# A change to a kernel

A Trainium2 kernel in Tile for eight cores. Each change is traced through the code before it is run; then its result is given, and at the end why.

## The inputs

From the reference program:

~~~python
kernel_name = 'mk_flamingo_gated_d2_seqx_r8_106057'
~~~

The reference program's inputs, by name, type and shape, before any split over the cores:

~~~text
x: bfloat16 [4, 256, 128]
ctx_768: bfloat16 [4, 512, 96]
g_xattn: bfloat16 [2]
g_ffn: bfloat16 [2]
L0_xattn_Wq: bfloat16 [128, 128]
L0_xattn_bq: bfloat16 [128]
L0_xattn_Wk: bfloat16 [96, 128]
L0_xattn_bk: bfloat16 [128]
L0_xattn_Wv: bfloat16 [96, 128]
L0_xattn_bv: bfloat16 [128]
L0_ffn_w_gate: bfloat16 [352, 128]
L0_ffn_w_up: bfloat16 [352, 128]
L0_ffn_w_down: bfloat16 [128, 352]
L1_xattn_Wq: bfloat16 [128, 128]
L1_xattn_bq: bfloat16 [128]
L1_xattn_Wk: bfloat16 [96, 128]
L1_xattn_bk: bfloat16 [128]
L1_xattn_Wv: bfloat16 [96, 128]
L1_xattn_bv: bfloat16 [128]
L1_xattn_W1: bfloat16 [128, 256]
L1_xattn_b1: bfloat16 [256]
L1_xattn_W2: bfloat16 [256, 128]
L1_xattn_b2: bfloat16 [128]
L1_ffn_Wr: bfloat16 [128, 8]
L1_ffn_W1: bfloat16 [8, 128, 512]
L1_ffn_b1: bfloat16 [8, 512]
L1_ffn_W2: bfloat16 [8, 512, 128]
L1_ffn_b2: bfloat16 [8, 128]
~~~

## The kernel

This version passes the check below. Lines that stand in the diff are not repeated here, as marked.

~~~python
import numpy as np
import concourse.tile as tile
from concourse import bass, mybir
F32 = mybir.dt.float32
BF16 = mybir.dt.bfloat16
I32 = mybir.dt.int32
U32 = mybir.dt.uint32
ALU = mybir.AluOpType
AF = mybir.ActivationFunctionType
AX = mybir.AxisListType
ET = mybir.EngineType
EPS = 1e-5
TIE = 1.0 - 2.0 ** -21
RND = 2.0 ** -22
FLOOR = 6e-12
LIMIT = 60.0
# ... lines 17 to 22 stand in the diff
        "ctx_768": (("core_a", "core_b"), None, None),
        "L0_ffn_w_gate": (CORES, None),
        "L0_ffn_w_up": (CORES, None),
        "L0_ffn_w_down": (CORES, None),
    }
def kernel(tc, ins, outs):
    nc = tc.nc
    with tc.sbuf_pool(name="sb", bufs=1) as sb, tc.manual_schedule():
        body(tc, nc, ins, outs[0], sb)
def body(tc, nc, ins, out, sb):
    v, s, g, pe, sy = nc.vector, nc.scalar, nc.gpsimd, nc.tensor, nc.sync
    group = [list(range(8))]
    def T(name, shape, dt=F32):
        return sb.tile(shape, dt, name=name)
    psum = {}
    def psum_pool(bufs):
        if psum:
            psum["cm"].__exit__(None, None, None)
        if bufs:
            psum["cm"] = tc.psum_pool(name="ps%d" % len(psum), bufs=bufs, reuse_waits="tile")
            psum["pool"] = psum["cm"].__enter__()
    def bank(name, dt=F32):
# ... lines 45 to 59 stand in the diff
    v.memset(ws[0:88, 128:176], 0.0)
    sy.dma_start(out=ws[0:44, 0:128], in_=ins["L0_ffn_w_gate"][:, :])
    sy.dma_start(out=ws[44:88, 0:128], in_=ins["L0_ffn_w_up"][:, :])
    sy.dma_start(out=ws[88:120, :], in_=ins["L0_ffn_w_down"].rearrange("r (h i) -> (r h) i", h=2))
    wv0 = T("wv0", [97, 128], BF16)
    sy.dma_start(out=wv0[0:96, :], in_=ins["L0_xattn_Wv"][:, :])
    sy.dma_start(out=wv0[96:97, :], in_=ins["L0_xattn_bv"][:].unsqueeze(0))
    gts = T("gts", [128, 4], BF16)
    sy.dma_start(out=gts[:, 0:2], in_=ins["g_xattn"][:].unsqueeze(0).broadcast_to([128, 2]))
    wk1 = T("wk1", [96, 128], BF16)
    sy.dma_start(out=wk1[:], in_=ins["L1_xattn_Wk"][:, :])
    wv1 = T("wv1", [97, 128], BF16)
    sy.dma_start(out=wv1[0:96, :], in_=ins["L1_xattn_Wv"][:, :])
    sy.dma_start(out=wv1[96:97, :], in_=ins["L1_xattn_bv"][:].unsqueeze(0))
    sy.dma_start(out=gts[:, 2:4], in_=ins["g_ffn"][:].unsqueeze(0).broadcast_to([128, 2]))
    wq1 = T("wq1", [128, 128], BF16)
    sy.dma_start(out=wq1[:], in_=ins["L1_xattn_Wq"][:, :])
    cols = T("cols", [128, 3], BF16)
    sy.dma_start(out=cols[:, 0:1], in_=ins["L1_xattn_bq"][:].unsqueeze(1))
    sy.dma_start(out=cols[:, 1:3], in_=ins["L1_xattn_b1"].rearrange("(j p) -> p j", p=128))
    b2b = T("b2b", [128, 128], BF16)
    sy.dma_start(out=b2b[:], in_=ins["L1_xattn_b2"][:].unsqueeze(0).broadcast_to([128, 128]))
    w11 = T("w11", [128, 256], BF16)
    sy.dma_start(out=w11[:], in_=ins["L1_xattn_W1"][:, :])
    w12 = T("w12", [128, 2, 272], BF16)
    sy.dma_start(out=w12[:, :, 0:128], in_=ins["L1_xattn_W2"].rearrange("(j p) d -> p j d", p=128))
    wr = T("wr", [128, 8], BF16)
    sy.dma_start(out=wr[:], in_=ins["L1_ffn_Wr"][:, :])
    mb1 = T("mb1", [128, 512], BF16)
    mb2 = T("mb2", [128, 128], BF16)
    v.memset(mb1[:], 0.0)
    v.memset(mb2[:], 0.0)
    sy.dma_start(out=mb1[0:8, :], in_=ins["L1_ffn_b1"][:, :])
    sy.dma_start(out=mb2[0:8, :], in_=ins["L1_ffn_b2"][:, :])
    onesf = T("onesf", [128, 128])
# ... lines 95 to 100 stand in the diff
    v.memset(mhalf[:], -0.5)
    stats = {}
    for nm in "abcd":
        st = stats[nm] = T("st" + nm, [128, 9])
        v.memset(st[:, 6:8], 0.0)
        v.memset(st[:, 8:9], 128 * EPS)
    pay = T("pay", [128, 120])
    wall = T("wall", [128, 8, 120])
    def wall_exchange():
        with tc.collective(replica_groups=group, shared_outs=[wall[:]], sems=1) as cc:
            (recv,) = cc.sems
            yield
            cc.remote_dma_broadcast_einops(wall[:], pay[:], remote_sem=recv, repeat="R p f -> S p R f")
            cc.wait_inc(recv, 16, acquire=[wall[:]])
        yield
    wx = wall_exchange()
    next(wx)
    identb = T("identb", [128, 128], BF16)
    g.affine_select(out=identb[:], in_=onesb[:], pattern=[[-1, 128]], compare_op=ALU.is_equal, fill=0.0, base=0, channel_multiplier=1)
    ident = T("ident", [128, 128])
    g.affine_select(out=ident[:], in_=onesf[:], pattern=[[-1, 128]], compare_op=ALU.is_equal, fill=0.0, base=0, channel_multiplier=1)
    ctxT = T("ctxT", [97, 512], BF16)
    v.memset(ctxT[96:97, :], 1.0)
    v0 = T("v0", [128, 4, 130])
    v.memset(v0[:, :, 128:130], 1.0)
    v.memset(pay[64:128, 88:120], 0.0)
    over = T("over", [128, 2], BF16)
    v.memset(over[:], 0.0)
    v1 = T("v1", [128, 4, 16, 9], BF16)
    v.memset(v1[:, :, :, 8:9], 1.0)
    iota8 = T("iota8", [128, 8], U32)
    for e in range(8):
        v.memset(iota8[:, e:e + 1], e)
    ohT = T("ohT", [128, 128], BF16)
    v.memset(ohT[:], 0.0)
# ... lines 136 to 142 stand in the diff
        v.bn_stats(out=st[:, 0:6], in_=xin)
        mv = T("mv" + nm + tag, [128, 2])
        v.bn_aggr(out=mv[:], in_=st[:])
        rstd = T("rstd" + nm + tag, [128, 1])
        g.tensor_tensor(out=rstd[:], in0=mv[:, 1:2], in1=mhalf[:], op=ALU.pow)
        return mv[:, 0:1], rstd[:]
    def transposed(xin, nm, dt=F32, eng=v):
        p = bank("pt" + nm, dt)
        pe.transpose(p[:, 0:128], xin, ident[:] if dt == F32 else identb[:])
# ... lines 152 to 158 stand in the diff
        bc = lambda t: t.unsqueeze(2).broadcast_to([P, nb, 16])
        am = T("am" + nm, [P, nb])
        v.tensor_reduce(out=am[:], in_=red, axis=AX.X, op=ALU.max, apply_absolute_value=True)
        yield "am"
        rc = T("rc" + nm, [P, nb])
        sneg = T("sneg" + nm, [P, nb], dt)
        if floor:
# ... lines 166 to 172 stand in the diff
        xn = T("fx" + nm, [P, n])
        v.scalar_tensor_tensor(out=w3(xn[:]), in0=src, scalar=6 * TIE / (1.0 if rstd is None else FLOOR), in1=bc(rc[:]), op0=ALU.mult, op1=ALU.mult)
        xs = T("fs" + nm, [P, n])
        s.mul(xs[:], xn[:], RND)
        yield "fx"
        ex = T("fe" + nm, [P, n])
        v.tensor_scalar(out=ex[:].bitcast(I32), in0=xn[:].bitcast(I32), scalar1=0x7F800000, scalar2=0x400000, op0=ALU.bitwise_and, op1=ALU.bitwise_or)
# ... lines 180 to 186 stand in the diff
        yield "ft"
        q = T("fq" + nm, [P, n], dt)
        v.scalar_tensor_tensor(out=q[:], in0=ex[:], scalar=1.5, in1=t[:], op0=ALU.max, op1=ALU.subtract)
        yield "fq"
        r = T("fr" + nm, [P, n], dt)
        eng.tensor_tensor(out=w3(r[:]), in0=w3(q[:]), in1=bc(sneg[:]), op=ALU.mult)
        yield r
    def until(gen, stop):
        for x in gen:
            if not isinstance(x, str) or x == stop:
                return x
# ... lines 198 to 213 stand in the diff
    xnT = transposed(xn[:], "a")
    pb = bank("pb")
# ... lines 216 to 221 stand in the diff
    with nc.allow_low_precision(reason="sums of one 1"):
        v.tensor_reduce(out=bones[:], in_=identb[:].rearrange("p (h d) -> p h d", d=8), axis=AX.X, op=ALU.add)
    pq = bank("pq")
    pe.matmul(pq[0:96, 0:128], a0[:], xnT[:], start=True, stop=True)
    qhi = T("qhi", [96, 128], BF16)
    v.tensor_scalar(out=qhi[:], in0=pq[0:96, 0:128], scalar1=bqk[:], scalar2=None, op0=ALU.add)
    qlo = T("qlo", [96, 128], BF16)
    v.scalar_tensor_tensor(out=qlo[:], in0=pq[0:96, 0:128], scalar=bqk[:], in1=qhi[:], op0=ALU.add, op1=ALU.subtract)
    ws3 = ws[:].rearrange("p (b k) -> p b k", k=16)
    qw = quant("w", 120, ws3, ws3, floor=True)
    tg = T("tg", [128, 4])
    p0 = T("p0", [128, 512])
    x1 = T("x1", [128, 128])
    x2 = T("x2", [128, 128])
    mx = T("mx", [128, 1])
    def scores0(safe):
        pst = bank("pst")
        if safe:
# ... lines 240 to 245 stand in the diff
            pe.matmul(pst[:, c * 128:(c + 1) * 128], onesb[:], dg[:], start=False, stop=True, skip_group_check=True)
# ... lines 247 to 252 stand in the diff
        rs = T("rs" + "s" * safe, [128, 1])
        v.reciprocal(rs[:], po[:, 128:129])
        v.scalar_tensor_tensor(out=x1[:], in0=po[:, 0:128], scalar=rs[:], in1=xb[:], op0=ALU.mult, op1=ALU.add)
    s.activation(tg[:, 0:2], gts[:, 0:2], AF.Tanh)
# ... lines 257 to 262 stand in the diff
    attend0(False)
    pwt = bank("pwt")
    pe.transpose(pwt[:, 0:120], wq[:, 0:128], ident[0:120, 0:120])
    pe.transpose(pwt[0:88, 120:240], wq[:, 0:88], ident[0:120, 0:120])
    pe.transpose(pwt[0:88, 240:360], wq[:, 88:176], ident[0:120, 0:120])
# ... lines 268 to 273 stand in the diff
    for d in (sy.dma_start(out=m1[:], in_=ins["L1_ffn_W1"].rearrange("e d f -> d e f")),
              sy.dma_start(out=m2[:], in_=ins["L1_ffn_W2"].rearrange("e (p c) d -> p e c d", c=4))):
        tc.add_manual_dep(d.ins, sent.ins.name, mybir.DependencyInfo(mybir.DependencyClass.Sync, mybir.DependencyReason.DATA), reason="leave the DMA engines to the exchange")
    wallb = wall[:].rearrange("p r f -> p (r f)").bitcast(BF16).rearrange("p (r f) -> p r f", r=8)
    km = T("km", [128, 4, 512], BF16)
    ksq = T("ksq", [128, 512], BF16)
    kn = T("kn", [16, 1])
    def context1():
        psc = bank("psc")
        pe.matmul(psc[:], qhi[:], ctxT[0:96, :], start=True, stop=False)
        pe.matmul(psc[:], qlo[:], ctxT[0:96, :], start=False, stop=True)
        pk = bank("pk")
        pe.matmul(pk[:], wk1[:], ctxT[0:96, :], start=True, stop=True)
        pv1 = bank("pv1")
# ... lines 288 to 310 stand in the diff
    cols1 = T("cols1", [128, 3])
    wm = T("wm", [128, 2])
    wrf = T("wrf", [128, 8])
    def ffn0(tag=""):
        mean, rstd = ln_stats(x1[:], "b", tag)
        xc = T("xc" + tag, [128, 128])
        v.tensor_scalar(out=xc[:], in0=x1[:], scalar1=mean, scalar2=None, op0=ALU.subtract)
        xc3 = xc[:].rearrange("p (b k) -> p b k", k=16)
# ... lines 319 to 344 stand in the diff
                pht = bank("pht%d%d" % (h, j), BF16)
# ... lines 346 to 373 stand in the diff
                pe.matmul(pf[:, 0:128].rearrange("p (r q) -> p r q", r=8), hTs[h][:, j * 128:(j + 1) * 128], w, start=(h == 0 and j == 0), stop=(h == 1 and j == 1))
        v.scalar_tensor_tensor(out=x2[:], in0=pf[:, 0:128], scalar=tg[:, 2:3], in1=x1[:], op0=ALU.mult, op1=ALU.add)
    ffn0()
    p1 = T("p1", [128, 16, 512], BF16)
    on = T("on", [128, 128], BF16)
    q1 = T("q1", [128, 128], BF16)
    def queries1(tag=""):
# ... lines 381 to 387 stand in the diff
    def at(hh):
        return hh if isinstance(hh, int) else bass.ds(hh, 1)
    def scores1(hh, gp, safe=None):
        pt = pair("pt1")
        for c in range(4):
            for i in range(2):
                gi = 2 * gp + i
                r = slice(gi * 32, gi * 32 + 32)
                o = pt[:, i, c * 128:(c + 1) * 128]
                pe.matmul(o, km[r, hh, c * 128:(c + 1) * 128], q1[r, :], start=True, stop=safe is None)
# ... lines 398 to 411 stand in the diff
        n = 3 if k == 0 else 1
        po4 = po.rearrange("p (a r d) -> p a r d", r=n, d=9)
        rc1 = T("rc1%d" % k, [128, 4, n])
        v.reciprocal(rc1[:], po4[:, :, :, 8])
        v.tensor_tensor(out=on[:].rearrange("p (a r d) -> p a r d", r=4, d=8)[:, :, r, :], in0=po4[:, :, :, 0:8], in1=rc1[:].unsqueeze(3).broadcast_to([128, 4, n, 8]), op=ALU.mult)
    x2b = T("x2b", [128, 128])
    x2c = T("x2c", [128, 128])
    x2r = T("x2r", [128, 8])
    def residual1(tag=""):
        v.scalar_tensor_tensor(out=x2b[:], in0=b2b[:], scalar=tg[:, 1:2], in1=x2[:], op0=ALU.mult, op1=ALU.add)
        stx = T("stx" + tag, [128, 6])
        v.bn_stats(out=stx[:], in_=x2b[:])
        mvx = T("mvx" + tag, [128, 2])
        v.bn_aggr(out=mvx[:], in_=stx[:])
        v.tensor_scalar(out=x2c[:], in0=x2b[:], scalar1=mvx[:, 0:1], scalar2=None, op0=ALU.subtract)
        yield
        x2cT = transposed(x2c[:], "x" + tag)
        yield
        pr = bank("pr")
        pe.matmul(pr[:, 0:8], x2cT[:], wrf[:], start=True, stop=True)
        v.tensor_copy(x2r[:], pr[:, 0:8])
        yield
    w12T = T("w12T", [128, 256], BF16)
    selB = T("selB", [128, 1])
    mbg = {k: T("mb1%s" % k, [128, 512], BF16) for k in ("B", 5, 6, 7)}
    flag = T("flag", [1, 1], I32)
    r1 = residual1()
    steps = [(hh, gp) for hh in range(4) for gp in range(2)]
    pts = {0: scores1(*steps[0])}
    for k, (hh, gp) in enumerate(steps):
        if k + 1 < 8:
            pts[k + 1] = scores1(*steps[k + 1])
        s.activation(p1[:, hh * 4 + 2 * gp:hh * 4 + 2 * gp + 2, :], pts[k][:], AF.Exp, scale=SC1)
# ... lines 445 to 453 stand in the diff
            qn = T("qn", [16, 1])
            v.tensor_reduce(out=qn[:], in_=pqn[0:16, 0:128], axis=AX.X, op=ALU.max)
# ... lines 456 to 462 stand in the diff
            pov = bank("pov")
            pe.matmul(pov[0:1, 0:1], over[:, 0:1], onesb[:, 0:1], start=True, stop=False)
            pe.matmul(pov[0:1, 0:1], over[:, 1:2], onesb[:, 0:1], start=False, stop=True)
# ... lines 466 to 485 stand in the diff
        attend0(True)
        ffn0("s")
        queries1("s")
        for _ in residual1("s"):
            pass
        selm = T("selm", [128, 4])
        v.tensor_reduce(out=selm[:], in_=ident[:].rearrange("p (j r) -> p r j", r=32)[:, 0:4, :], axis=AX.X, op=ALU.add)
        selb = T("selb", [128, 128], BF16)
        v.tensor_scalar(out=selb[:], in0=onesb[:], scalar1=selm[:, 0:1], scalar2=None, op0=ALU.mult)
        with tc.For_i(0, 4, 1) as hh:
            kmh = T("kmh", [128, 512], BF16)
            v.tensor_copy(kmh[:], km[:, bass.ds(hh, 1), :].rearrange("p o k -> p (o k)"))
            v1h = T("v1h", [128, 4, 4, 9], BF16)
            v.tensor_copy(v1h[:], v1v[:, :, :, bass.ds(hh, 1), :].rearrange("p c a o d -> p c a (o d)"))
            mxp = T("mxp", [128, 128], BF16)
            v.memset(mxp[:], 0.0)
            for gi in range(4):
                psx = bank("psx")
                r = slice(gi * 32, gi * 32 + 32)
                pe.matmul(psx[:], q1[r, :], kmh[r, :], start=True, stop=True)
                mt = T("mt%d" % gi, [128, 1])
                v.tensor_reduce(out=mt[:], in_=psx[:], axis=AX.X, op=ALU.max)
                v.tensor_scalar(out=mxp[:, gi * 32:gi * 32 + 1], in0=mt[:], scalar1=-1.0, scalar2=None, op0=ALU.mult)
            pm = bank("pm", BF16)
            pe.transpose(pm[:, 0:128], mxp[:], identb[:])
            nmx = T("nmx", [128, 128], BF16)
            v.tensor_copy(nmx[:], pm[:, 0:128])
            pos = bank("pos")
            for gp in range(2):
                pt = pair("pts")
                for c in range(4):
                    for i in range(2):
                        gi = 2 * gp + i
                        r = slice(gi * 32, gi * 32 + 32)
                        o = pt[:, i, c * 128:(c + 1) * 128]
                        pe.matmul(o, kmh[r, c * 128:(c + 1) * 128], q1[r, :], start=True, stop=False)
                        pe.matmul(o, selb[r, :], nmx[r, :], start=False, stop=True)
                s.activation(p1[:, 12 + 2 * gp:14 + 2 * gp, :], pt[:], AF.Exp, scale=SC1)
                for i in range(2):
                    a = 2 * gp + i
# ... lines 526 to 541 stand in the diff
        pe.matmul(py[:, 256:264], h1[:, j * 128:(j + 1) * 128], w12[:, j, 264:272], start=False, stop=(j == 1))
    x3c = T("x3c", [128, 128])
# ... lines 544 to 549 stand in the diff
    s.copy(x3Tb[:], ptr[:, 0:128])
    st = stats["d"]
    v.bn_stats(out=st[:, 0:6], in_=x3c[:])
    l8 = T("l8", [128, 8])
    v.max(out=l8[:], in_=lg[:])
    mv = T("mvd", [128, 2])
    v.bn_aggr(out=mv[:], in_=st[:])
    rstd = T("rstdd", [128, 1])
    g.tensor_tensor(out=rstd[:], in0=mv[:, 1:2], in1=mhalf[:], op=ALU.pow)
    li = T("li", [128, 8], U32)
    v.max_index(out=li[:], in_max=l8[:], in_values=lg[:])
    oh = T("oh", [128, 8], BF16)
# ... lines 562 to 589 stand in the diff
        pk3 = poh[k // 2][:].rearrange("p (e t) -> p e t", e=4)[:, 2 * (k % 2):2 * (k % 2) + 2, :]
        v.tensor_tensor(out=xm[:, 2 * k:2 * k + 2, :], in0=pk3, in1=x3Tb[:].unsqueeze(1).broadcast_to([128, 2, 128]), op=ALU.mult)
    ph = {k: bank("ph%s" % k) for k in ("B", 5, 6, 7)}
    def first(key, es_):
        for c in range(4):
            pe.matmul(ph[key][:, c * 128:(c + 1) * 128], mbg[key][:].rearrange("e (f c) -> e c f", c=4)[:, c, :], ohT[:, 0:128], start=(c == 0), stop=False, skip_group_check=True)
# ... lines 596 to 604 stand in the diff
    v.tensor_tensor(out=pgt[:], in0=pmx[:], in1=tg[:, 3:4], op=ALU.mult)
    hg = T("hg", [128, 4, 128], BF16)
    hm = T("hm", [128, 8, 4, 128], BF16)
    for j in range(2):
        s.activation(hg[:, 2 * j:2 * j + 2, :].rearrange("p c t -> p (c t)"), ph["B"][:, j * 256:(j + 1) * 256], AF.Gelu)
    for e in (5, 6, 7):
        s.activation(hm[:, e].rearrange("p c t -> p (c t)"), ph[e][:], AF.Gelu)
    pz = bank("pz")
    pe.matmul(pz[:, 0:128], ohT[:, 0:128], mb2[:], start=True, stop=False)
    for j in range(2):
        cs = slice(2 * j, 2 * j + 2)
        g.tensor_tensor(out=hm[:, 4, cs, :], in0=hg[:, cs, :], in1=ohb[:, 4, :].unsqueeze(1).broadcast_to([128, 2, 128]), op=ALU.mult)
# ... lines 617 to 622 stand in the diff
        for e in range(4):
            for c in (2 * j, 2 * j + 1):
                second(e, c)
        if j == 0:
            for c in range(4):
                second(5, c)
    for e in (6, 4, 7):
        for c in range(4):
            second(e, c)
    mine = T("mine", [128, 128], BF16)
    v.scalar_tensor_tensor(out=mine[:], in0=pz[:, 0:128], scalar=pgt[:], in1=x3[:], op0=ALU.mult, op1=ALU.add)
    every = T("every", [128, 1024], BF16)
    with tc.collective(replica_groups=group, shared_outs=[every[:]], sems=1) as cc:
        (recv,) = cc.sems
        cc.remote_dma_broadcast_einops(every[:], mine[:], remote_sem=recv, repeat="R (a b) f -> S (R a) (b f)", sizes={"a": 16})
# ... lines 638 to 640 stand in the diff
~~~

## The check

Each version is built for the chip and then run in the instruction-level simulator with its race detector on. The run must end, and the outputs must be finite and agree with the reference within bounds. A version can fail by a data race, a semaphore race, a deadlock, NaN or inf, wrong values, a read of memory that it has not written, or a refusal by the build. The simulator fills memory that was never written with NaN and refuses most reads of bytes that still belong to an earlier tile. Tile gives a tile its slot at its first write; tiles of one tag take their slots in the order in which the code first writes them, while other ready work may be reordered; a deadlock over slots is found when the kernel is built.

## Change 1, to the kernel above

~~~diff
--- before.py
+++ after.py
@@ -17,6 +17,7 @@
 SC0 = 1.0 / np.sqrt(128.0)
 SC1 = 1.0 / np.sqrt(8.0)
 CORES = ("core_a", "core_b", "hbm")
+WARM = {}
 def input_shard_spec():
     return {
         "x": (("core_a", "core_b"), "hbm", None),
@@ -45,15 +46,26 @@
         return psum["pool"].tile([128, 512 if dt == F32 else 1024], dt, name=name, tag="bank")
     def pair(name):
         return psum["pool"].tile([128, 2, 512], F32, name=name, tag="pair", bufs=2)
-    psum_pool(8)
+    spare_pool = tc.psum_pool(name="spare", bufs=1)
+    spare = spare_pool.__enter__().tile([128, 512], F32, name="spare")
+    psum_pool(7)
+    zeros = T("zeros", [128, 512], BF16)
+    v.memset(zeros[:], 0.0)
+    def warm(key):
+        n = WARM.get(key, 1)
+        while n > 0:
+            k = min(n, 4)
+            pe.matmul(spare[:, 0:128 * k], zeros[:, 0:128], zeros[:, 0:128 * k], start=True, stop=True)
+            n -= k
+    warm("start")
     xb = T("xb", [128, 128], BF16)
     sy.dma_start(out=xb[:], in_=ins["x"][0])
     wq0 = T("wq0", [128, 128], BF16)
     s.dma_start(out=wq0[:], in_=ins["L0_xattn_Wq"][:, :])
+    wk0 = T("wk0", [96, 128], BF16)
+    sy.dma_start(out=wk0[:], in_=ins["L0_xattn_Wk"][:, :])
     ctx = T("ctx", [128, 4, 96], BF16)
     sy.dma_start(out=ctx[:], in_=ins["ctx_768"][0].rearrange("(p c) k -> p c k", c=4))
-    wk0 = T("wk0", [96, 128], BF16)
-    s.dma_start(out=wk0[:], in_=ins["L0_xattn_Wk"][:, :])
     bq0 = T("bq0", [128, 1], BF16)
     sy.dma_start(out=bq0[:], in_=ins["L0_xattn_bq"][:].unsqueeze(1))
     ws = T("ws", [120, 176], BF16)
@@ -95,6 +107,8 @@
     v.memset(onesf[:], 1.0)
     onesb = T("onesb", [128, 128], BF16)
     v.memset(onesb[:], 1.0)
+    euler = T("euler", [128, 8])
+    v.memset(euler[:], float(np.e))
     junk = T("junk", [128, 8])
     s.activation(junk[:], onesf[:, 0:8], AF.Exp)
     mhalf = T("mhalf", [128, 1])
@@ -136,7 +150,7 @@
     h2s = []
     for h in range(2):
         t = T("h2%d" % h, [128, 11, 17])
-        v.memset(t[:, :, 16:17], 2 * FLOOR)
+        v.memset(t[:, :, 16:17], FLOOR)
         h2s.append(t)
     def ln_stats(xin, nm, tag=""):
         st = stats[nm]
@@ -152,7 +166,7 @@
         xt = T("xT" + nm, [128, 128], dt)
         (s.copy if eng is s else v.tensor_copy)(xt[:], p[:, 0:128])
         return xt
-    def quant(nm, P, src, red, floor=False, rstd=None, f=1.0, dt=F32, eng=v):
+    def quant(nm, P, src, red, floor=False, rstd=None, dt=F32, eng=v):
         nb = src.shape[1]
         n = nb * 16
         w3 = lambda t: t.rearrange("p (b k) -> p b k", k=16)
@@ -166,7 +180,7 @@
             v.tensor_scalar(out=am[:], in0=am[:], scalar1=FLOOR, scalar2=None, op0=ALU.max)
         v.reciprocal(rc[:], am[:])
         if rstd is None:
-            g.tensor_scalar(out=sneg[:], in0=am[:], scalar1=-f / (6 * RND), scalar2=0.0, op0=ALU.mult, op1=ALU.add)
+            g.tensor_scalar(out=sneg[:], in0=am[:], scalar1=-1.0 / (6 * RND), scalar2=0.0, op0=ALU.mult, op1=ALU.add)
         yield "rc"
         if rstd is not None:
             v.tensor_scalar(out=rc[:], in0=rc[:], scalar1=FLOOR, scalar2=rstd, op0=ALU.mult, op1=ALU.min)
@@ -180,7 +194,7 @@
         if rstd is not None:
             s6 = T("s6" + nm, [P, nb])
             v.tensor_scalar(out=s6[:], in0=am[:], scalar1=rstd, scalar2=FLOOR, op0=ALU.mult, op1=ALU.max)
-            g.tensor_scalar(out=sneg[:], in0=s6[:], scalar1=-f / (6 * RND), scalar2=0.0, op0=ALU.mult, op1=ALU.add)
+            g.tensor_scalar(out=sneg[:], in0=s6[:], scalar1=-1.0 / (6 * RND), scalar2=0.0, op0=ALU.mult, op1=ALU.add)
         yield "fe"
         t = T("ft" + nm, [P, n])
         v.scalar_tensor_tensor(out=t[:], in0=ex[:], scalar=1.5, in1=xs[:], op0=ALU.max, op1=ALU.add)
@@ -198,16 +212,18 @@
     mean, rstd = ln_stats(xb[:], "a")
     pw = bank("pw", BF16)
     pe.transpose(pw[:, 0:128], wq0[:], identb[:])
+    warm("wk0")
+    pe.transpose(pw[:, 128:224], wk0[:], identb[0:96, 0:96])
+    wqkT = T("wqkT", [128, 224], BF16)
+    s.copy(wqkT[:], pw[:, 0:224])
     pct = bank("pct", BF16)
     for c in range(4):
         pe.transpose(pct[0:96, c * 128:(c + 1) * 128], ctx[:, c, :], identb[:])
-    pe.transpose(pw[:, 128:224], wk0[:], identb[0:96, 0:96])
-    wqkT = T("wqkT", [128, 224], BF16)
-    s.copy(wqkT[:], pw[:, 0:224])
     pa = bank("pa")
     pe.matmul(pa[:, 0:96], wqkT[:, 0:128], wqkT[:, 128:224], start=True, stop=True)
     a0 = T("a0", [128, 96])
     s.copy(a0[:], pa[:, 0:96])
+    warm("xna")
     xn = T("xna", [128, 128])
     v.tensor_scalar(out=xn[:], in0=xb[:], scalar1=mean, scalar2=rstd, op0=ALU.subtract, op1=ALU.mult)
     v.tensor_copy(ctxT[0:96, :], pct[0:96, 0:512])
@@ -216,6 +232,7 @@
     pe.matmul(pb[0:96, 0:1], wqkT[:, 128:224], bq0[:], start=True, stop=True)
     bqk = T("bqk", [96, 1])
     s.copy(bqk[:], pb[0:96, 0:1])
+    warm("pq")
     hmask = T("hmask", [128, 4])
     v.tensor_reduce(out=hmask[:], in_=identb[:].rearrange("p (j h d) -> p h j d", h=4, d=8), axis=AX.XY, op=ALU.add)
     bones = T("bones", [128, 16], BF16)
@@ -240,6 +257,8 @@
             dg = T("dg", [128, 128], BF16)
             v.tensor_scalar(out=dg[:], in0=identb[:], scalar1=mx[:], scalar2=-1.0, op0=ALU.mult, op1=ALU.mult)
         for i, q in enumerate((qhi, qlo)):
+            if i and not safe:
+                warm("pst2")
             for c in range(4):
                 pe.matmul(pst[:, c * 128:(c + 1) * 128], ctxT[0:96, c * 128:(c + 1) * 128], q[:], start=(i == 0 and c == 0), stop=(i == 1 and not safe), skip_group_check=True)
         for c in range(4 * safe):
@@ -247,6 +266,8 @@
         for j in range(2):
             s.activation(p0[:, j * 256:(j + 1) * 256], pst[:, j * 256:(j + 1) * 256], AF.Exp, scale=SC0)
     def attend0(safe):
+        if not safe:
+            warm("po")
         po = bank("po")
         for c in range(4):
             pe.matmul(po[:, 0:130], p0[:, c * 128:(c + 1) * 128], v0[:, c, :], start=(c == 0), stop=(c == 3))
@@ -257,6 +278,7 @@
     pv = bank("pv")
     for c in range(4):
         pe.matmul(pv[:, c * 128:(c + 1) * 128], ctxT[:, c * 128:(c + 1) * 128], wv0[:], start=True, stop=True)
+    warm("pst")
     s.activation(v0[:, :, 0:128], pv[:].rearrange("p (c d) -> p c d", c=4), AF.Copy, scale=tg[:, 0:1])
     scores0(False)
     wq = until(qw, None)
@@ -268,6 +290,7 @@
     s.copy(pay[:, 0:88], pwt[:, 0:88])
     payb = pay[:].bitcast(BF16)
     sent = s.copy(payb[0:88, 176:240].rearrange("p (j r) -> p j r", j=2), pwt[0:88, 120:360].rearrange("p (j r) -> p j r", j=2)[:, :, 88:120])
+    warm("pwt")
     next(wx)
     m1 = T("m1", [128, 8, 512], BF16)
     m2 = T("m2", [128, 8, 4, 128], BF16)
@@ -288,23 +311,23 @@
         for c in range(4):
             pe.matmul(pv1[:, c * 128:(c + 1) * 128], ctxT[:, c * 128:(c + 1) * 128], wv1[:], start=True, stop=True)
         s.activation(ksq[:], pk[:], AF.Square)
-        for h in range(2):
-            s.mul(km[:, h, :], pk[:], hmask[:, h:h + 1])
+        warm("pkn")
         pkn = bank("pkn")
         pe.matmul(pkn[0:16, :], bones[:], ksq[:], start=True, stop=True)
+        warm("xq")
         yield
-        for h in range(2, 4):
+        for h in range(4):
             s.mul(km[:, h, :], pk[:], hmask[:, h:h + 1])
         s.activation(tg[:, 2:4], gts[:, 2:4], AF.Tanh)
+        s.copy(v1[:, :, :, 0:8].rearrange("p c h d -> p (c h) d"), pv1[:].rearrange("p (ch d) -> p ch d", d=8))
+        s.activation(junk[:], onesf[:, 0:8], AF.Silu)
+        yield
         s.copy(cols1[:], cols[:])
-        s.copy(v1[:, :, :, 0:8].rearrange("p c h d -> p (c h) d"), pv1[:].rearrange("p (ch d) -> p ch d", d=8))
         v.tensor_reduce(out=mx[:], in_=psc[:], axis=AX.X, op=ALU.max)
         mabs = T("mabs", [128, 1])
         v.tensor_reduce(out=kn[:], in_=pkn[0:16, :], axis=AX.X, op=ALU.max)
         v.scalar_tensor_tensor(out=mabs[:], in0=mx[:], scalar=-1.0, in1=mx[:], op0=ALU.mult, op1=ALU.max)
-        v.tensor_reduce(out=wm[:], in_=w12[:, :, 0:128], axis=AX.X, op=ALU.add)
         v.tensor_scalar(out=over[:, 0:1], in0=mabs[:], scalar1=LIMIT / SC0, scalar2=None, op0=ALU.is_gt)
-        g.tensor_scalar(out=wm[:], in0=wm[:], scalar1=1.0 / 128, scalar2=0.0, op0=ALU.mult, op1=ALU.add)
         g.tensor_copy(wrf[:], wr[:])
         yield
     c1 = context1()
@@ -319,26 +342,29 @@
         if not tag:
             next(c1)
         xq = until(quant("x" + tag, 128, xc3, xc3, rstd=rstd), None)
+        if not tag:
+            next(c1)
         xqT = transposed(xq[:], "q" + tag)
         if not tag:
             next(c1)
-        pgu = [[bank("pg%d" % h), bank("pu%d" % h)] for h in range(2)]
-        ths, us, qs, hTs = [], [], [], []
-        for h in range(2):
+            warm("pgu")
+        pgu, sgs, hTs = [], [], []
+        def gate_up(h):
+            pgu.append([bank("pg%d" % h), bank("pu%d" % h)])
             R = slice(4 * h, 4 * h + 4)
-            gate, up = pgu[h][0][:, 0:176], pgu[h][1][:, 0:176]
+            gate, up = (q[:, 0:176] for q in pgu[h])
             pe.matmul(gate.rearrange("p (r n) -> p r n", r=4), xqT[:], wall[:, R, 0:44], start=True, stop=True)
             pe.matmul(up.rearrange("p (r n) -> p r n", r=4), xqT[:], wall[:, R, 44:88], start=True, stop=True)
-            th = T("th%d" % h + tag, [128, 176])
-            s.activation(th[:], gate, AF.Tanh, scale=0.5)
-            ths.append(th)
-        def silu(h):
-            gate, up = pgu[h][0][:, 0:176], pgu[h][1][:, 0:176]
-            u = T("u%d" % h + tag, [128, 176])
-            v.scalar_tensor_tensor(out=u[:], in0=ths[h][:], scalar=1.0, in1=gate, op0=ALU.add, op1=ALU.mult)
-            yield
-            v.tensor_tensor(out=h2s[h][:, :, 0:16], in0=u[:].rearrange("p (b k) -> p b k", k=16), in1=up.rearrange("p (b k) -> p b k", k=16), op=ALU.mult)
-            yield
+            sg = T("sg%d" % h + tag, [128, 176])
+            s.activation(sg[:], gate, AF.Silu)
+            sgs.append(sg)
+        def product(h):
+            v.tensor_tensor(out=h2s[h][:, :, 0:16], in0=sgs[h][:].rearrange("p (b k) -> p b k", k=16), in1=pgu[h][1][:, 0:176].rearrange("p (b k) -> p b k", k=16), op=ALU.mult)
+        gate_up(0)
+        if tag:
+            product(0)
+        gate_up(1)
+        s.activation(junk[:], onesf[:, 0:8], AF.Exp)
         def flip(h, hq):
             hqT = T("hqT%d" % h + tag, [88, 256], BF16)
             for j in range(2):
@@ -346,28 +372,33 @@
                 pe.transpose(pht[0:88, 0:128], hq[:, j * 88:(j + 1) * 88], identb[:])
                 (s.copy if j == 1 or h == 0 else v.tensor_copy)(hqT[:, j * 128:(j + 1) * 128], pht[0:88, 0:128])
             hTs.append(hqT)
-        si = [silu(0), silu(1)]
-        qs = [quant("h%d" % h + tag, 128, h2s[h][:, :, 0:16], h2s[h][:], f=0.5, dt=BF16, eng=(g, v)[h]) for h in range(2)]
-        next(si[0]); next(si[0])
+        qs = [quant("h%d" % h + tag, 128, h2s[h][:, :, 0:16], h2s[h][:], dt=BF16, eng=(g, v)[h]) for h in range(2)]
+        if not tag:
+            product(0)
         next(qs[0])
-        next(si[1])
-        next(qs[0])
-        next(si[1])
+        product(1)
         next(qs[0])
         next(qs[1])
         next(qs[0])
         next(qs[1])
         next(qs[1])
         next(qs[0])
+        next(qs[0])
         next(qs[1])
         next(qs[0])
         hq0 = next(qs[0])
         next(qs[1])
         next(qs[1])
+        if not tag:
+            warm("pht0")
         flip(0, hq0)
+        if not tag:
+            warm("pht1")
         hq1 = next(qs[1])
         flip(1, hq1)
         pf = bank("pf")
+        if not tag:
+            warm("pf")
         for h in range(2):
             for j in range(2):
                 w = wallb[0:88, :, 176 + j * 32:208 + j * 32].rearrange("p r (q h) -> p r q h", h=2)[:, :, :, h]
@@ -381,7 +412,11 @@
         mean, rstd = ln_stats(x2[:], "c", tag)
         xn = T("xnc" + tag, [128, 128], BF16)
         v.tensor_scalar(out=xn[:], in0=x2[:], scalar1=mean, scalar2=rstd, op0=ALU.subtract, op1=ALU.mult)
+        if not tag:
+            warm("lnc")
         xnT = transposed(xn[:], "c" + tag, BF16)
+        if not tag:
+            warm("pq1")
         pq1 = bank("pq1")
         pe.matmul(pq1[:, 0:128], wq1[:], xnT[:], start=True, stop=True)
         v.tensor_scalar(out=q1[:], in0=pq1[:, 0:128], scalar1=cols1[:, 0:1], scalar2=None, op0=ALU.add)
@@ -398,14 +433,16 @@
                 if safe:
                     pe.matmul(o, safe[0][r, :], safe[1][r, :], start=False, stop=True)
         return pt
-    psum_pool(4)
+    psum_pool(2)
     queries1()
-    po1 = [bank("po1"), bank("po1b")]
+    warm("pt0")
+    po1 = psum["pool"].tile([128, 512], F32, name="po1", tag="acc", bufs=1)
     v1v = v1[:].rearrange("p c (a r) d -> p c a r d", r=4)
     def av(hh, gp):
         for i in range(2):
             a = 2 * gp + i
-            o = po1[0][:, (a * 3 + hh) * 9:(a * 3 + hh) * 9 + 9] if hh < 3 else po1[1][:, a * 9:a * 9 + 9]
+            k = a * 3 + hh if hh < 3 else 12 + a
+            o = po1[:, k * 9:k * 9 + 9]
             for c in range(4):
                 pe.matmul(o, p1[:, hh * 4 + a, c * 128:(c + 1) * 128], v1v[:, c, a, hh, :], start=(c == 0), stop=(c == 3))
     def normalized1(k, r, po):
@@ -445,9 +482,11 @@
         if k == 0:
             qsq = T("qsq", [128, 128], BF16)
             g.tensor_tensor(out=qsq[:], in0=q1[:], in1=q1[:], op=ALU.mult)
+            v.tensor_reduce(out=selB[:], in_=ident[:, 0:5], axis=AX.X, op=ALU.add)
+            v.tensor_reduce(out=wm[:], in_=w12[:, :, 0:128], axis=AX.X, op=ALU.add)
+            next(r1)
+            v.tensor_scalar(out=wm[:], in0=wm[:], scalar1=1.0 / 128, scalar2=None, op0=ALU.mult)
             v.tensor_tensor(out=w12[:, :, 128:256], in0=w12[:, :, 0:128], in1=wm[:].unsqueeze(2).broadcast_to([128, 2, 128]), op=ALU.subtract)
-            v.tensor_reduce(out=selB[:], in_=ident[:, 0:5], axis=AX.X, op=ALU.add)
-            next(r1)
         if k == 1:
             pqn = bank("pqn")
             pe.matmul(pqn[0:16, 0:128], bones[:], qsq[:], start=True, stop=True)
@@ -456,7 +495,6 @@
             qk = T("qk", [16, 1])
             v.tensor_tensor(out=qk[:], in0=qn[:], in1=kn[:], op=ALU.mult)
             v.tensor_scalar(out=over[0:16, 1:2], in0=qk[:], scalar1=(LIMIT / SC1) ** 2, scalar2=None, op0=ALU.is_gt)
-            next(r1)
             for key, sel in (("B", selB[:]), (5, ident[:, 5:6]), (6, ident[:, 6:7]), (7, ident[:, 7:8])):
                 g.tensor_scalar(out=mbg[key][:], in0=mb1[:], scalar1=sel, scalar2=0.0, op0=ALU.mult, op1=ALU.add)
         if k == 2:
@@ -466,20 +504,23 @@
             v.tensor_copy(flag[:], pov[0:1, 0:1])
             next(r1)
         if k == 3:
+            next(r1)
+        if k == 4:
             pwt2 = bank("pwt2", BF16)
             for j in range(2):
                 pe.transpose(pwt2[:, j * 128:(j + 1) * 128], w12[:, j, 128:256], identb[:])
             v.tensor_copy(w12T[:], pwt2[:, 0:256])
-        if k == 4:
+        if k == 5:
             pwr = bank("pwr")
             for j in range(2):
                 pe.matmul(pwr[:, j * 8:(j + 1) * 8], w12T[:, j * 128:(j + 1) * 128], wr[:], start=True, stop=True)
             pw3 = pwr[:, 0:16].rearrange("p (j e) -> p j e", e=8)
             v.tensor_copy(w12[:, :, 256:264], pw3)
             v.tensor_tensor(out=w12[:, :, 264:272], in0=pw3, in1=w12[:, :, 256:264], op=ALU.subtract)
+        warm("at%d" % k)
         if k < 6:
             av(hh, gp)
-    normalized1(0, slice(0, 3), po1[0][:, 0:108])
+    normalized1(0, slice(0, 3), po1[:, 0:108])
     bad = nc.values_load(flag[0:1, 0:1], min_val=0, max_val=256, skip_runtime_bounds_check_because="the flag is only compared with zero")
     with tc.If(bad > 0):
         scores0(True)
@@ -526,16 +567,21 @@
                     for c in range(4):
                         pe.matmul(pos[:, a * 9:a * 9 + 9], p1[:, 12 + a, c * 128:(c + 1) * 128], v1h[:, c, a, :], start=(c == 0), stop=(c == 3))
             normalized1(2, bass.ds(hh, 1), pos[:, 0:36])
+    warm("av")
     av(3, 0)
     av(3, 1)
-    normalized1(1, slice(3, 4), po1[1][:, 0:36])
-    onT = transposed(on[:], "o", BF16, eng=s)
+    normalized1(1, slice(3, 4), po1[:, 108:144])
+    s.activation(junk[:], onesf[:, 0:8], AF.Gelu)
+    warm("on")
+    onT = transposed(on[:], "o", BF16)
+    warm("ph1")
     ph1 = [bank("ph1a"), bank("ph1b")]
     h1 = T("h1", [128, 256], BF16)
     for j in range(2):
         pe.matmul(ph1[j][:, 0:128], w11[:, j * 128:(j + 1) * 128], onT[:], start=True, stop=True)
     v.tensor_scalar(out=h1[:, 0:128], in0=ph1[0][:, 0:128], scalar1=cols1[:, 1:2], scalar2=0.0, op0=ALU.add, op1=ALU.max)
     s.activation(h1[:, 128:256], ph1[1][:, 0:128], AF.Relu, bias=cols1[:, 2:3])
+    warm("py")
     py = bank("py")
     for j in range(2):
         pe.matmul(py[:, 0:264], h1[:, j * 128:(j + 1) * 128], w12[:, j, 0:264], start=(j == 0), stop=False)
@@ -544,6 +590,7 @@
     v.scalar_tensor_tensor(out=x3c[:], in0=py[:, 128:256], scalar=tg[:, 1:2], in1=x2c[:], op0=ALU.mult, op1=ALU.add)
     lg = T("lg", [128, 8])
     v.scalar_tensor_tensor(out=lg[:], in0=py[:, 256:264], scalar=tg[:, 1:2], in1=x2r[:], op0=ALU.mult, op1=ALU.add)
+    warm("ptr")
     ptr = bank("ptr")
     pe.transpose(ptr[:, 0:128], x3c[:], ident[:])
     x3Tb = T("x3Tb", [128, 128], BF16)
@@ -562,28 +609,28 @@
     v.tensor_tensor(out=oh[:], in0=iota8[:], in1=li[:, 0:1].broadcast_to([128, 8]), op=ALU.is_equal)
     x3 = T("x3", [128, 128])
     v.scalar_tensor_tensor(out=x3[:], in0=py[:, 0:128], scalar=tg[:, 1:2], in1=x2b[:], op0=ALU.mult, op1=ALU.add)
-    psum_pool(8)
+    psum_pool(7)
     poh = [bank("poh%d" % k) for k in range(2)]
     pohb = [bank("pohb%d" % k) for k in range(2)]
     ohx = lambda e: oh[:, e:e + 1].broadcast_to([128, 128])
+    warm("oh")
     for e in range(5):
         pe.matmul(pohb[e // 4][:, (e % 4) * 128:(e % 4 + 1) * 128], ohx(e), identb[:], start=True, stop=True)
-    pot = bank("pot")
-    pe.matmul(pot[0:8, 0:128], oh[:], identb[:], start=True, stop=True)
     ohb = T("ohb", [128, 5, 128], BF16)
     s.copy(ohb[:, 0:4, :].rearrange("p e t -> p (e t)"), pohb[0][:])
     s.copy(ohb[:, 4, :], pohb[1][:, 0:128])
-    s.copy(ohT[0:8, 0:128], pot[0:8, 0:128])
     dgr = T("dgr", [128, 128], BF16)
     v.tensor_scalar(out=dgr[:], in0=identb[:], scalar1=rstd[:], scalar2=None, op0=ALU.mult)
-    nl = T("nl", [128, 1])
-    v.scalar_tensor_tensor(out=nl[:], in0=l8[:, 0:1], scalar=-1.0, in1=rstd[:], op0=ALU.mult, op1=ALU.mult)
+    warm("dgr")
     for e in range(8):
         pe.matmul(poh[e // 4][:, (e % 4) * 128:(e % 4 + 1) * 128], ohx(e), dgr[:], start=True, stop=True)
+    pot = bank("pot")
+    pe.matmul(pot[0:8, 0:128], oh[:], identb[:], start=True, stop=True)
+    s.copy(ohT[0:8, 0:128], pot[0:8, 0:128])
     ee = T("ee", [128, 8])
-    es = T("es", [128, 1])
-    s.activation(ee[:], lg[:], AF.Exp, bias=nl[:], scale=rstd[:], accum_out=es[:])
-    s.activation(junk[:], onesf[:, 0:8], AF.Gelu)
+    v.tensor_scalar(out=ee[:], in0=lg[:], scalar1=l8[:, 0:1], scalar2=rstd[:], op0=ALU.subtract, op1=ALU.mult)
+    ep = T("ep", [128, 8])
+    g.tensor_tensor(out=ep[:], in0=euler[:], in1=ee[:], op=ALU.pow)
     xm = T("xm", [128, 8, 128], BF16)
     m1v = m1[:].rearrange("d e (f c) -> d e c f", c=4)
     for k in range(4):
@@ -596,9 +643,12 @@
         for e in es_:
             for c in range(4):
                 pe.matmul(ph[key][:, c * 128:(c + 1) * 128], m1v[:, e, c, :], xm[:, e, :], start=False, stop=(e == es_[-1]), skip_group_check=True)
+    warm("xm")
     first("B", range(5))
     for e in (5, 6, 7):
         first(e, (e,))
+    es = T("es", [128, 1])
+    v.tensor_reduce(out=es[:], in_=ep[:], axis=AX.X, op=ALU.add)
     pmx = T("pmx", [128, 1])
     v.reciprocal(pmx[:], es[:])
     pgt = T("pgt", [128, 1])
@@ -617,6 +667,7 @@
         for k in range(2):
             e2 = slice(2 * k, 2 * k + 2)
             v.tensor_tensor(out=hm[:, e2, cs, :], in0=hg[:, cs, :].unsqueeze(1).broadcast_to([128, 2, 2, 128]), in1=ohb[:, e2, :].unsqueeze(2).broadcast_to([128, 2, 2, 128]), op=ALU.mult)
+    warm("hm")
     def second(e, c):
         pe.matmul(pz[:, 0:128], hm[:, e, c, :], m2[:, e, c, :], start=False, stop=(e == 7 and c == 3))
     for j in range(2):
@@ -638,3 +689,4 @@
         cc.wait_inc(recv, 16, acquire=[every[:]])
     sy.dma_start(out=out.rearrange("b s d -> (b s d)").rearrange("(p f) -> p f", p=128), in_=every[:])
     psum_pool(0)
+    spare_pool.__exit__(None, None, None)
~~~

### Trace

1. Hunks in order.
 - `WARM = {}`.
 - New `spare` PSUM pool (one bank), `psum_pool(8)` becomes 7, `zeros` and `warm` added; `wk0` loads on `sy` ahead of `ctx`.
 - `euler` [128,8].
 - h2 floor column `2 * FLOOR` becomes `FLOOR`; `quant` loses `f`.
 - `pw`/`pct` transposes reordered; many `warm(...)` calls.
 - `context1` gets a third yield; its `wm` work moves to step k=0.
 - `ffn0` uses `AF.Silu`, `gate_up` and `product`; new order of `next(qs[..])`.
 - `psum_pool(4)` becomes 2, with `po1` in tag `acc`, one tile for all four `hh`.
 - r1, `pwt2` and `pwr` move by a step; `onT` is copied by VectorE.
 - Last pool 8 becomes 7, `pot` moves after `poh`; softmax by GpSimd `pow`.
 - `spare_pool` closes last.

2. PSUM total. Phase one: 7 `bank` + 1 spare = 8 banks. Phase two: `bank` 2, `pair` bufs=2 of [128,2,512] fp32 = 4 banks, `acc` 1, spare 1: 8. Phase three: 7 + 1 = 8. The Trainium skill gives 8 banks of 2 KiB per partition, so each phase fits exactly. Closing order is `psum_pool(0)` and then spare, which was opened first: last in, first out.

3. `warm`. `WARM.get(key, 1)` gives n=1, so k=1 and one matmul of `zeros[:, 0:128]` with itself into `spare[:, 0:128]`; n becomes 0 and the loop ends. `zeros` is filled by `v.memset(zeros[:], 0.0)` before `warm("start")`. Nothing reads `spare`; only TensorE writes it. Does `warm("pst2")`, inside pst's accumulation group, clear pst's bits? The Trainium skill's PSUM page limits a `first_mm` clear to the bank that holds the output, and spare is its own bank. Closed.

4. Early reorder. `wk0` is written by its DMA before `pe.transpose(pw[:, 128:224], wk0[:], identb[0:96, 0:96])`, and `identb` is made earlier. `wqkT` copies columns 0:224 after both transposes. The two bf16 transposes into one bank accumulate nothing. First writes: pw, pct, pa, pta, pb, pq, pv use seven slots; pst is the eighth and takes one released by `wqkT`'s copy, which comes earlier. Closed.

5. `context1`. Yields: after pkn; after `AF.Silu` on junk; at the end. Calls with no tag: `next(c1)` before `quant`, after `xq`, after `xqT`. Three and three. First stage opens psc, pk, pv1, pkn: four of seven. Second stage reads pk into all four `km` heads and pv1 into `v1`; `ptq` is the next bank; third stage reads psc and pkn. Then pg0, pu0, pg1, pu1 make four live tiles. No excess. `cols1`, `wrf` and `kn` are written in the third stage, before `queries1` and the step loop. Closed.

6. Scale of the hidden activation. Before, `u = (tanh(g/2)+1)*g` is twice silu, with floor column `2 * FLOOR` and f=0.5 in `sneg`. Now `sg` is silu itself, the floor is `FLOOR`, and `sneg` uses -1/(6 RND). `rc` is 1/am, so `xn` is unchanged by the common factor, and am is halved where f is doubled. Do other callers rely on f? The "x" and "w" calls used the default 1.0. Values match. `product` has one PSUM input, `pgu[h][1]`, and `sgs[h]` in SBUF: legal on VectorE.

7. Quantizer order. `quant` yields am, rc, fx, fe, ft, fq, r: seven. qs[0] is stepped: am; then (after `product(1)`) rc; fx; fe; ft; fq; and `hq0` receives r. qs[1]: am, rc, fx, fe, ft, fq, and `hq1` receives the seventh. `product(0)` precedes qs[0]'s am both ways: without tag directly, with tag after `gate_up(0)`. `product(1)` precedes qs[1]'s first step. Counts agree.

8. Two banks inside the `If`: can four gate/up tiles deadlock? With tag "s", `ptqs` is copied out, pg0 and pu0 take both slots, Silu reads pg0, `product(0)` reads pu0, and only then does `gate_up(1)` write pg1 and pu1. Their readers, the second Silu and `product(1)`, precede `flip`. Each pht is copied before the next is needed, then pf is read into `x2`. queries1: ptc, pq1. residual1: ptx, pr. In the `For_i`: psx four times, each reduced before the second one after it; then pm, copied out; then pos, while the scores use `pair`. At most two are live. Closed.

9. Two banks in the step loop. ptc and pq1; k=1 pqn; k=2 pov, then (after the flag copy) ptx; k=3 pr; k=4 pwt2; k=5 pwr. Every tile is read in its own step. r1's stages: k=0, 2, 3, three `next` calls against three yields, so `x2r` exists before `lg`. `wm` is reduced from `w12[:, :, 0:128]` and scaled before the subtraction at k=0; `w12T` at k=4 precedes pwr at k=5. After the `If`: pto, then ph1a, with ph1b taking pto's slot once `onT` is copied; py follows h1's first half, ptr takes ph1b's slot after the Relu; py is read last by `x3`. Two suffice.

10. `po1` as one bank. Heads 0 to 2 use k = a*3+hh: 0 to 11, columns 0 to 107. Head 3 uses 12+a: columns 108 to 143, read as `po1[:, 108:144]`. Does `start` of head 3 destroy earlier sums? Each group of four matmuls finishes before the next starts, and the Trainium skill's PSUM page says the clear affects bits, not data. `normalized1(0, ...)` reads 0:108 before `av(3, 0)` writes the same bank; Tile orders a same-bank pair of two engines in one tensor, so no collision. Tag `acc` keeps the bank through the `If`, where nothing touches it.

11. Last phase. First writes: pohb0, pohb1, poh0, poh1, pot, phB, ph5 fill seven. ph6 and ph7 take slots already free by the `ohb` copies; pz takes another after the `xm` products and the `ohT` copy. All of those readers come earlier in the code, so no cycle. `ohT` is copied before `first("B", range(5))`.

12. Softmax. `ee` = (lg - max)*rstd, at most zero; `ep` = e to that power; `es` sums eight, with one term equal to 1, so the reciprocal is finite. `l8`, `rstd` and `euler` are written earlier. GpSimd operands are all SBUF fp32, and `ALU.pow` in `g.tensor_tensor` has the form already used for `rstd`. The value equals the old exponential sum.

13. Added SBUF is about 1 KiB for `zeros` plus small tiles, with `u`/`th` replaced by `sg`. Removed names `si`, `ths`, `nl`, `po1[0]` have no printed remaining reader. The junk activations write a tile that no compute consumes.

14. Weighing: no fault found. The riskiest point is the two-slot `bank` tag inside the `If`; `if tag: product(0)` before `gate_up(1)` closes it. A leftover uncertainty is Silu's numerical closeness ahead of the coarse quantizer. The forecast is a pass.

Verdict before the run: it passes the check (chance of passing: 86 in 100).

### Result

The version passed the check.

## Why change 1 passed

A near version deadlocked:

~~~text
concourse.bass_interp.DeadlockException: Deadlock detected!
Tile pst_685 (needed by I-684, BassTileConditionalBlock from kernel.py::520) is waiting for a slot of tag 'bank' of pool 'ps2' (bufs=3); only 1 of that tag's slots is held (by po1_484), but this control-flow block can't start until as many are free as its body uses.
If the tiles on a line above must be live at the same time, raise bufs= for their tag or give some of them another tag.
Core 0, ins I-942, InstMatmult from kernel.py::58 deadlocked waiting for instruction I-684, BassTileConditionalBlock from kernel.py::520 to start in instruction I-942
[cut]
~~~

From that version to this one:

~~~diff
--- before.py
+++ after.py
@@ -349,9 +349,9 @@
             next(c1)
             warm("pgu")
-        pgu = [[bank("pg%d" % h), bank("pu%d" % h)] for h in range(2)]
-        sgs, hTs = [], []
-        for h in range(2):
+        pgu, sgs, hTs = [], [], []
+        def gate_up(h):
+            pgu.append([bank("pg%d" % h), bank("pu%d" % h)])
             R = slice(4 * h, 4 * h + 4)
-            gate, up = pgu[h][0][:, 0:176], pgu[h][1][:, 0:176]
+            gate, up = (q[:, 0:176] for q in pgu[h])
             pe.matmul(gate.rearrange("p (r n) -> p r n", r=4), xqT[:], wall[:, R, 0:44], start=True, stop=True)
             pe.matmul(up.rearrange("p (r n) -> p r n", r=4), xqT[:], wall[:, R, 44:88], start=True, stop=True)
@@ -359,7 +359,11 @@
             s.activation(sg[:], gate, AF.Silu)
             sgs.append(sg)
-        s.activation(junk[:], onesf[:, 0:8], AF.Exp)
         def product(h):
             v.tensor_tensor(out=h2s[h][:, :, 0:16], in0=sgs[h][:].rearrange("p (b k) -> p b k", k=16), in1=pgu[h][1][:, 0:176].rearrange("p (b k) -> p b k", k=16), op=ALU.mult)
+        gate_up(0)
+        if tag:
+            product(0)
+        gate_up(1)
+        s.activation(junk[:], onesf[:, 0:8], AF.Exp)
         def flip(h, hq):
             hqT = T("hqT%d" % h + tag, [88, 256], BF16)
@@ -370,5 +374,6 @@
             hTs.append(hqT)
         qs = [quant("h%d" % h + tag, 128, h2s[h][:, :, 0:16], h2s[h][:], dt=BF16, eng=(g, v)[h]) for h in range(2)]
-        product(0)
+        if not tag:
+            product(0)
         next(qs[0])
         product(1)
@@ -429,8 +434,8 @@
                     pe.matmul(o, safe[0][r, :], safe[1][r, :], start=False, stop=True)
         return pt
-    psum_pool(3)
+    psum_pool(2)
     queries1()
     warm("pt0")
-    po1 = bank("po1")
+    po1 = psum["pool"].tile([128, 512], F32, name="po1", tag="acc", bufs=1)
     v1v = v1[:].rearrange("p c (a r) d -> p c a r d", r=4)
     def av(hh, gp):
~~~

The easiest place to break is the `If` body, which asks for PSUM slots while `po1` stays live across it. The message states the rule: "this control-flow block can't start until as many are free as its body uses". In the near version `psum_pool(3)` gave tag `bank` three slots and `po1 = bank("po1")` held one of them until after the block. Its `ffn0` also took four tiles, pg0, pu0, pg1 and pu1, before `product(0)` read any. With only one of the three slots held the block still could not start, so its body used all three, and only two could ever be free.

The first of two edits in this version removes that. `po1` moves to `tag="acc", bufs=1`, so with `psum_pool(2)` no `bank` slot is held by a tile that outlives the block. With `if tag: product(0)` ahead of `gate_up(1)`, pg0 and pu0 are both read before pg1 and pu1 are first written, so two slots serve the body.

The bank total is the same either way: 3 + 4 + 1 before, 2 + 1 + 4 + 1 now. The near run shows the block's wait on `po1`; what the four-tile order alone would do with two slots is not run.

On a chip. No chip run of this version is shown, and a pass in the simulator leaves that open.

The trace in hindsight. The forecast was right. Step 8 decided it, with step 10's "Tag `acc` keeps the bank through the `If`". Step 8 tested order inside the body, but did not state the message's entry rule, that the block waits until as many slots are free as its body uses; the pass settles that two suffice.



The pass also settles step 14's doubt on Silu within the check's bounds.

To carry over. When a change splits PSUM slots between tags around a Tile `If`, count the slots the body uses and subtract from `bufs` every tile of that tag that stays live across the block where nothing in the block touches it; the block cannot start unless what is left covers that count.
